# A change to a kernel

A Trainium2 kernel in Tile for eight cores. Each change is traced through the code before it is run; then its result is given, and at the end why.

## The inputs

From the reference program:

~~~python
kernel_name = 'mk_rec_standalone_d1_rec_r8_ec5f32'
_drawn_inputs = setup_float32
def setup_float32(seed: int=0):
    np.random.seed(seed)
    _w = jnp.asarray
    def _rec_inputs():
        import jax
        import jax.numpy as jnp
        _rk = jax.random.key(0)
        r_x0 = jax.random.bernoulli(jax.random.fold_in(_rk, 1), 1e-05, (1024, 12500)).astype(jnp.float32)
        r_x1 = jax.random.bernoulli(jax.random.fold_in(_rk, 2), 2e-05, (1024, 6250)).astype(jnp.float32)
        r_x2 = jax.random.bernoulli(jax.random.fold_in(_rk, 3), 5e-05, (1024, 2500)).astype(jnp.float32)
        r_x3 = jax.random.bernoulli(jax.random.fold_in(_rk, 4), 0.0001, (1024, 1250)).astype(jnp.float32)
        r_x4 = jax.random.bernoulli(jax.random.fold_in(_rk, 5), 0.0002, (1024, 625)).astype(jnp.float32)
        r_x5 = jax.random.bernoulli(jax.random.fold_in(_rk, 6), 0.0005, (1024, 250)).astype(jnp.float32)
        r_x6 = jax.random.bernoulli(jax.random.fold_in(_rk, 7), 0.001, (1024, 1000)).astype(jnp.float32)
        r_x7 = jax.random.bernoulli(jax.random.fold_in(_rk, 8), 0.002, (1024, 500)).astype(jnp.float32)
        r_x8 = jax.random.bernoulli(jax.random.fold_in(_rk, 9), 0.005, (1024, 200)).astype(jnp.float32)
        r_x9 = jax.random.bernoulli(jax.random.fold_in(_rk, 10), 0.01, (1024, 100)).astype(jnp.float32)
        return (r_x0, r_x1, r_x2, r_x3, r_x4, r_x5, r_x6, r_x7, r_x8, r_x9)
    r_x0, r_x1, r_x2, r_x3, r_x4, r_x5, r_x6, r_x7, r_x8, r_x9 = _rec_inputs()
    def _L0_rec_setup():
        import jax, jax.numpy as jnp
        import numpy as np
        VOCABS = [12500, 6250, 2500, 1250, 625, 250, 1000, 500, 200, 100]
        BATCH = 1024
        EMB_DIM = 64
        key = jax.random.key(0)
        inp = {}
        for i, v in enumerate(VOCABS):
            key, k_idx, k_w = jax.random.split(key, 3)
            idx = jax.random.randint(k_idx, (BATCH,), 0, v)
            inp[f'x{i}'] = jax.nn.one_hot(idx, v, dtype=jnp.float32)
            inp[f'w{i}'] = jax.random.normal(k_w, (v, EMB_DIM), dtype=jnp.float32) * 0.05
        return inp
    _L0_rec_all = _L0_rec_setup()
    _L0_rec_in = {k: v for k, v in _L0_rec_all.items() if k in ('w0', 'w1', 'w2', 'w3', 'w4', 'w5', 'w6', 'w7', 'w8', 'w9')}
    del _L0_rec_all
    return {'r_x0': r_x0, 'r_x1': r_x1, 'r_x2': r_x2, 'r_x3': r_x3, 'r_x4': r_x4, 'r_x5': r_x5, 'r_x6': r_x6, 'r_x7': r_x7, 'r_x8': r_x8, 'r_x9': r_x9, 'L0_rec_w0': _L0_rec_in['w0'], 'L0_rec_w1': _L0_rec_in['w1'], 'L0_rec_w2': _L0_rec_in['w2'], 'L0_rec_w3': _L0_rec_in['w3'], 'L0_rec_w4': _L0_rec_in['w4'], 'L0_rec_w5': _L0_rec_in['w5'], 'L0_rec_w6': _L0_rec_in['w6'], 'L0_rec_w7': _L0_rec_in['w7'], 'L0_rec_w8': _L0_rec_in['w8'], 'L0_rec_w9': _L0_rec_in['w9']}
def setup_float32(seed=0):
    import zlib
    import numpy as np
    out = dict(_drawn_inputs(seed))
    spreads = {}
    factors = {}
    for name, (base, spread) in spreads.items():
        noise = np.random.default_rng([zlib.crc32(name.encode()), seed]).standard_normal(out[name].shape)
        drawn = base * np.exp(spread * noise) if base else spread * noise
        out[name] = jnp.asarray(drawn.astype(out[name].dtype))
    for name, factor in factors.items():
        out[name] = (out[name] * factor).astype(out[name].dtype)
    return out
def setup_inputs():
    return {k: jnp.asarray(v).astype(jnp.bfloat16) for k, v in setup_float32(0).items()}
~~~

## The kernel

This version passes the check below.

~~~python
import numpy as np
from concourse import bass, mybir
from concourse.libnrt import PhysicalAddress, get_dma_mask_from_physical, logical_to_physical_core_id
BF = mybir.dt.bfloat16
F32 = mybir.dt.float32
U32 = mybir.dt.uint32
ET = mybir.EngineType
ACTF = mybir.ActivationFunctionType
ALU = mybir.AluOpType
V = [12500, 6250, 2500, 1250, 625, 250, 1000, 500, 200, 100]
NH = 8
XW = 896
NXT = 4
NPS = 3
END = 1000
def input_shard_spec():
    return {}
class Part:
    def __init__(self, table, off, g0, starts, width, lo=0, hi=None):
        self.t, self.off, self.g0, self.starts, self.width = table, off, g0, starts, width
        self.lo, self.hi = lo, hi
def plan(rank):
    if rank == 0:
        segs = [(0, 5), (320, 5)]
        parts = [(0, 0, 0, [9940 + 640 * g for g in range(4)], 640)]
    elif rank <= 5:
        segs = [(0, 4), (256, 4), (512, 5)]
        base, wd, t = {1: (0, 828, 0), 2: (3312, 828, 0), 3: (6624, 829, 0), 4: (0, 782, 1), 5: (3122, 782, 1)}[rank]
        parts = [(t, 0, 0, [base + wd * g for g in range(4)], wd)]
    elif rank == 6:
        segs = [(0, 5), (320, 5), (640, 4)]
        parts = [
            (2, 0, 0, [0, 620, 1240, 1860], 640),
            (7, 640, 0, [0, 248], 256),
            (8, 640, 2, [0], 256),
            (9, 640, 3, [0], 100),
        ]
    else:
        segs = [(0, 5), (320, 5), (640, 4)]
        parts = [
            (3, 0, 0, [0, 310, 620, 930], 320),
            (4, 320, 0, [0, 310], 320),
            (5, 320, 2, [0], 256),
            (6, 640, 0, [0, 248, 496, 744], 256),
        ]
    return segs, parts
SLOTS = {
    6: [(2, [(0, 0, 128), (1, 0, 128)]), (7, [(2, 0, 64)]), (8, [(2, 64, 32)]), (9, [(2, 96, 32)])],
    7: [(3, [(0, 0, 128)]), (4, [(1, 0, 64)]), (5, [(1, 64, 32)]), (6, [(2, 0, 128)])],
}
SENDS = {6: [(0, 1, 192), (1, 3, 512)], 7: [(0, 4, 256)]}
def x_loads(rank, h):
    segs, parts = plan(rank)
    out = []
    for t, off, g0, starts, wd in parts:
        stride = starts[1] - starts[0] if len(starts) > 1 else 0
        groups = [(g0, starts, wd)]
        if h == NH - 1 and starts[-1] + wd > V[t]:
            groups = [(g0, starts[:-1], wd)] if len(starts) > 1 else []
            groups.append((g0 + len(starts) - 1, starts[-1:], V[t] - starts[-1]))
        for gg, ss, ww in groups:
            mine = [i for i, (c, n) in enumerate(segs) if c < off + ww and off < c + 64 * n]
            cuts = [[i] for i in mine]
            if rank == 6 and 0 < h < NH - 1:
                cuts = [mine]
            for cut in cuts:
                a = max(off, segs[cut[0]][0])
                c, n = segs[cut[-1]]
                b = min(off + ww, c + 64 * n)
                out.append((cut, t, a, gg, len(ss), stride, ss[0] + a - off, b - a))
    return out
def x_pads(rank, h):
    segs, _ = plan(rank)
    width = segs[-1][0] + 64 * segs[-1][1]
    holes = []
    for g in range(4):
        cov = sorted((a, a + wd) for _, _, a, gg, ng, _, _, wd in x_loads(rank, h) if gg <= g < gg + ng)
        at = 0
        for a, b in cov + [(width, width)]:
            if a > at:
                holes.append([g, 1, at, a])
            at = max(at, b)
    if {(a, b) for _, _, a, b in holes} and all((0, 1) and sum(1 for q in holes if q[2:] == p[2:]) == 4 for p in holes):
        return [[0, 4, a, b] for a, b in sorted({(a, b) for _, _, a, b in holes})]
    return holes
def w_plan(rank):
    segs, parts = plan(rank)
    loads, zeroed = [], set()
    for t, off, g0, starts, wd in parts:
        for si, (c, n) in enumerate(segs):
            if not (c < off + wd and off < c + 64 * n):
                continue
            run, lo = 2 * n, c - off
            if len(starts) < 4:
                zeroed.add(si)
            todo = []
            for g, s in enumerate(starts):
                dup = max(0, min(starts[g - 1] + wd, V[t]) - s - lo) if g else 0
                rows = min(V[t] - s - lo, 32 * run)
                assert dup % run == 0
                if dup or rows < 32 * run:
                    zeroed.add(si)
                todo.append((dup // run, rows // run, rows % run))
            g = 0
            while g < len(starts):
                e = g
                while e < len(starts) and todo[e][:2] == todo[g][:2]:
                    e += 1
                r0, r1, _ = todo[g]
                d = starts[1] - starts[0] if len(starts) > 1 else 0
                if (r0, r1) == (0, 32):
                    loads.append((si, g0 + g, e - g, 0, 32, t, starts[g] + lo, d, run))
                elif r1 > r0:
                    for k in range(g, e):
                        loads.append((si, g0 + k, 1, r0, r1 - r0, t, starts[k] + lo + r0 * run, 0, run))
                for k in range(g, e):
                    if todo[k][2]:
                        loads.append((si, g0 + k, 1, r1, 1, t, starts[k] + lo + r1 * run, 0, todo[k][2]))
                g = e
    return loads, zeroed
def phys_of(logical, node):
    return PhysicalAddress.from_phys(logical_to_physical_core_id(logical, node, trn_type="TRN2"), node_id=node)
class Track:
    def __init__(self, engines, sems):
        self.e, self.s = engines, sems
        self.n = {k: 0 for k in engines}
        self.seen = {k: {} for k in engines}
        self.wr, self.rd = {}, {}
    def wait(self, eng, token, **kw):
        sem, val, name = token
        if self.seen[eng].get(name, 0) < val:
            self.e[eng].wait_ge(sem, val, **kw)
            self.seen[eng][name] = val
    def mark(self, key, token):
        self.wr.setdefault(key, []).append(token)
    def need(self, eng, reads, writes, strict=False):
        toks = []
        for k in reads:
            toks += self.wr.get(k, [])
        for k in writes:
            toks += [t for t in self.wr.get(k, []) + self.rd.get(k, []) if strict or t[2] != eng]
        best = {}
        for t in toks:
            if t[2] == eng == "pe":
                continue
            if t[1] > best.get(t[2], (None, 0, None))[1]:
                best[t[2]] = t
        for t in best.values():
            self.wait(eng, t)
    def op(self, eng, fn, reads=(), writes=(), more=False):
        self.need(eng, reads, writes)
        inst = fn()
        self.n[eng] += 1
        inst.then_inc(self.s[eng], 1)
        tok = (self.s[eng], self.n[eng], eng)
        for k in writes:
            if more:
                self.wr.setdefault(k, []).append(tok)
            else:
                self.wr[k] = [tok]
                self.rd[k] = []
        for k in reads:
            self.rd.setdefault(k, []).append(tok)
        return tok
    def close(self):
        for k, e in self.e.items():
            left = END - self.n[k]
            assert left > 0
            e.drain().then_inc(self.s[k], left)
def kernel(tc, ins, outs):
    nc = tc.nc
    xs = [ins[f"r_x{i}"] for i in range(10)]
    ws = [ins[f"L0_rec_w{i}"] for i in range(10)]
    out = outs[0]
    eye_dram = nc.inline_tensor(np.eye(128).astype(mybir.dt.np(BF)), name="eyes")
    def dram(t, offset, pattern):
        return bass.AP(t.tensor if hasattr(t, "tensor") else t, offset, pattern)
    import contextlib
    with contextlib.ExitStack() as st:
        pool = st.enter_context(tc.sbuf_pool(name="sb", bufs=1))
        pps = st.enter_context(tc.psum_pool(name="pps", bufs=1))
        x = [pool.tile([128, 4 * XW], BF, name=f"x{h}") for h in range(NH)]
        w = pool.tile([128, 14 * 128], BF, name="w")
        wm = pool.tile([128, 3 * 640], BF, name="wm")
        w2 = pool.tile([128, 14 * 128], BF, name="wsq")
        xt = [pool.tile([128, 14 * 128], F32, name=f"xt{i}") for i in range(NXT)]
        x2 = [pool.tile([128, 14 * 256], BF, name=f"xsq{i}") for i in range(NXT)]
        eye = pool.tile([128, 128], BF, name="eye")
        raw = [pool.tile([128, 384], BF, name=f"raw{b}") for b in range(NH)]
        stg = [pool.tile([128, 896], BF, name=f"stg{b}") for b in range(NH)]
        ot = [pool.tile([128, 704], BF, name=f"ot{b}") for b in range(NH)]
        tq = [pool.tile([128, 192], F32, name=f"tq{i}") for i in range(2)]
        ps = [pps.tile([128, 1024], F32, name=f"ps{i}") for i in range(NPS)]
        red = pps.tile([128, 1024], F32, name="red")
        E = {"sp": nc.sync, "act": nc.scalar, "pool": nc.gpsimd, "dve": nc.vector, "pe": nc.tensor}
        S = {k: tc.alloc_semaphore(f"s_{k}", fresh=True) for k in E}
        sx = {(h, s): tc.alloc_semaphore(f"sx{h}_{s}", fresh=True) for h in range(NH) for s in range(3)}
        sw = [tc.alloc_semaphore(f"sw{s}", fresh=True) for s in range(3)]
        swp = [tc.alloc_semaphore(f"swp{s}", fresh=True) for s in range(3)]
        se = tc.alloc_semaphore("se", fresh=True)
        ssend = tc.alloc_semaphore("ssend", fresh=True)
        srecv = [tc.alloc_semaphore(f"srecv{b}", fresh=True) for b in range(NH)]
        everything = [t[:] for t in [*x, w, wm, w2, *xt, *x2, eye, *raw, *stg, *tq, *ps, red]]
        done = {(S[k], END): list(everything) for k in E}
        with tc.tile_critical(name="all", done=done):
            for arm in nc.switch_core_id(engines=list(E.values()), n=256):
                rank = arm.logical % 8
                T = Track(E, S)
                segs, _ = plan(rank)
                ns = len(segs)
                j0s = [sum(n for _, n in segs[:i]) for i in range(ns)]
                slots = SLOTS.get(rank, [(None, [(i, 0, 128) for i in range(ns)])])
                nsl = len(slots)
                loads, zeroed = w_plan(rank)
                wcount = [[0, 0, 0], [0, 0, 0]]
                def wcols(si, rows):
                    a = j0s[si] * 128
                    return slice(a, a + rows * 64)
                for si in sorted(zeroed):
                    sl = wcols(si, 2 * segs[si][1])
                    T.op("pool", lambda: nc.gpsimd.memset(w[:, sl].bitcast(U32), 0), writes=[("w", si)])
                def load_w(l, eng):
                    si, g0, ng, r0, nr, t, row, d, rows = l
                    run = 2 * segs[si][1]
                    dst = w[32 * g0 + r0 : 32 * (g0 + ng - 1) + r0 + nr, wcols(si, rows)]
                    T.need(eng, [], [("w", si)] if si in zeroed else [], strict=True)
                    T.e[eng].dma_start(
                        out=dst,
                        in_=dram(ws[t], row * 64, [[d * 64, ng], [run * 64, nr], [1, rows * 64]]),
                    ).then_inc((swp if eng == "pool" else sw)[si], 16)
                    wcount[eng == "pool"][si] += 16
                split = (len(loads) + 1) // 2 if rank >= 6 else len(loads)
                for l in loads[:split]:
                    load_w(l, "act")
                ahead = 5
                def pad(h, eng):
                    for g, ng, a, b in x_pads(rank, h):
                        p0, np_ = 32 * g, 32 * ng
                        if a % 2:
                            v = x[h][:].rearrange("p (k c) -> p k c", k=4)[p0 : p0 + np_, :, a : a + 1]
                            T.op(eng, lambda: T.e[eng].memset(v, 0.0), writes=[("xp", h)], more=True)
                            a += 1
                        if b > a:
                            v = x[h][:].bitcast(U32).rearrange("p (k c) -> p k c", k=4)[p0 : p0 + np_, :, a // 2 : b // 2]
                            T.op(eng, lambda: T.e[eng].memset(v, 0), writes=[("xp", h)], more=True)
                order = []
                def load_x(h):
                    T.need("sp", [("xp", h)], [])
                    x3 = x[h][:].rearrange("p (k c) -> p k c", k=4)
                    loads_h = x_loads(rank, h)
                    for first in sorted({cut[0] for cut, *_ in loads_h}):
                        if len(order) >= ahead:
                            T.wait("sp", order[-ahead])
                        sem, name, n = sx[h, first], f"sx{h}_{first}", 0
                        for cut, t, a, g0, ng, d, c, wd in loads_h:
                            if cut[0] == first:
                                nc.sync.dma_start(
                                    out=x3[32 * g0 : 32 * (g0 + ng), :, a : a + wd],
                                    in_=dram(xs[t], h * 128 * V[t] + c, [[d, ng], [V[t], 128], [1, wd]]),
                                ).then_inc(sem, 16)
                                n += 16
                                segs_here = cut
                        order.append((sem, n, name))
                        for s in segs_here:
                            T.wr[("x", h, s)] = [order[-1]] + T.wr.get(("xp", h), [])
                pad(0, "dve")
                pad(1, "dve")
                if rank >= 6:
                    T.op("pool", lambda: nc.gpsimd.memset(wm[:].bitcast(U32), 0), writes=["wm"])
                    T.wait("pool", (S["pool"], T.n["pool"], "pool"))
                for h in range(NH):
                    if h > 1:
                        pad(h, "pool" if rank >= 6 and h % 2 == 0 else "dve")
                    load_x(h)
                    if h == 0:
                        for l in loads[split:]:
                            load_w(l, "pool")
                if rank >= 6:
                    T.wait("pool", (S["pool"], T.n["pool"], "pool"))
                if rank == 0:
                    nc.scalar.dma_start(out=eye[:], in_=eye_dram[:, :]).then_inc(se, 16)
                    T.wr["eye"] = [(se, 16, "se")]
                for si in range(ns):
                    T.wr[("w", si)] = [(sw[si], wcount[0][si], f"sw{si}"), (swp[si], wcount[1][si], f"swp{si}")]
                if rank == 5:
                    T.op("dve", lambda: nc.vector.memset(w[0:1, wcols(0, 6)], 0.0), writes=[("w", 0)], more=True)
                for si in range(ns):
                    sl = wcols(si, 2 * segs[si][1])
                    T.op("act", lambda: nc.scalar.activation(out=w2[:, sl], in_=w[:, sl], func=ACTF.Square), reads=[("w", si)], writes=[("w2", si)])
                masked = {}
                for i, (_, pieces) in enumerate(slots):
                    if pieces[0][2] < 128:
                        masked[i] = 640 * len(masked)
                def mask_weights():
                    for i, at in masked.items():
                        ((s, p0, np_),) = slots[i][1]
                        n = 128 * segs[s][1]
                        o = wm[p0 : p0 + np_, at : at + n]
                        T.op("dve", lambda: nc.vector.tensor_copy(out=o, in_=w[p0 : p0 + np_, wcols(s, 2 * segs[s][1])]), reads=[("w", s)], writes=["wm"], more=True)
                def transpose(h, s):
                    c, n = segs[s]
                    src = x[h][:].bitcast(F32).rearrange("p (k c) -> p k c", k=4)[:, :, c // 2 : c // 2 + 32 * n]
                    src = src.rearrange("p k (r j) -> p j k r", r=32)
                    dst = xt[h % NXT][:, j0s[s] * 128 : (j0s[s] + n) * 128]
                    T.op("dve", lambda: nc.vector.transpose(out=dst, in_=src), reads=[("x", h, s)], writes=[("xt", h % NXT, s)])
                def square(h, s, eng, a, b, part):
                    lo = j0s[s] * 256
                    o = x2[h % NXT][:, lo + a : lo + b]
                    i = xt[h % NXT][:].bitcast(BF)[:, lo + a : lo + b]
                    fn = {
                        "act": lambda: nc.scalar.activation(out=o, in_=i, func=ACTF.Square),
                        "dve": lambda: nc.vector.tensor_tensor(out=o, in0=i, in1=i, op=ALU.mult),
                        "pool": lambda: nc.gpsimd.tensor_tensor(out=o, in0=i, in1=i, op=ALU.mult),
                    }[eng]
                    T.op(eng, fn, reads=[("xt", h % NXT, s)], writes=[("x2", h % NXT, s, part)])
                def view(t, s):
                    return t.rearrange("p (j r two) -> p j r two", two=2, r=128)
                def products(h):
                    p = ps[h % NPS]
                    xv = view(xt[h % NXT][:].bitcast(BF), 0)
                    for i, (_, pieces) in enumerate(slots):
                        o = p[:, 512 - 64 * (nsl - i) : 512 - 64 * (nsl - i) + 64]
                        total = sum(2 * segs[s][1] for s, _, _ in pieces)
                        at = 0
                        for s, p0, np_ in pieces:
                            def go():
                                nonlocal at
                                for j in range(j0s[s], j0s[s] + segs[s][1]):
                                    for par in range(2):
                                        c = (j - j0s[s] if i in masked else j) * 128 + par * 64
                                        m = nc.tensor.matmul(
                                            o,
                                            lhsT=xv[:, j, :, par],
                                            rhs=wm[:, masked[i] + c : masked[i] + c + 64] if i in masked else w[:, c : c + 64],
                                            start=at == 0,
                                            stop=at == total - 1,
                                        )
                                        at += 1
                                return m
                            T.op("pe", go, reads=[("xt", h % NXT, s), "wm" if i in masked else ("w", s)], writes=[("ps", h % NPS)], more=at > 0 or i > 0)
                def squares(h, order):
                    p = ps[h % NPS]
                    xv = view(x2[h % NXT][:], 0)
                    total = sum(2 * n for _, n in segs)
                    at = 0
                    for s in order:
                        def go():
                            nonlocal at
                            for j in range(j0s[s], j0s[s] + segs[s][1]):
                                for par in range(2):
                                    m = nc.tensor.matmul(
                                        p[:, 512:576],
                                        lhsT=xv[:, j, :, par],
                                        rhs=w2[:, j * 128 + par * 64 : j * 128 + par * 64 + 64],
                                        start=at == 0,
                                        stop=at == total - 1,
                                    )
                                    at += 1
                            return m
                        T.op(
                            "pe", go,
                            reads=[("x2", h % NXT, s, q) for q in range(2)] + [("w2", s)],
                            writes=[("ps", h % NPS)], more=True,
                        )
                def finish_step(h):
                    n = 64 * (nsl + 1)
                    src = ps[h % NPS][:, 576 - n : 576]
                    if rank == 0:
                        T.op("act", lambda: nc.scalar.activation(out=stg[h][:, 0:128], in_=src, func=ACTF.Copy), reads=[("ps", h % NPS)], writes=[("stg", h)])
                    else:
                        T.op("act", lambda: nc.scalar.activation(out=raw[h][:, 0:n], in_=src, func=ACTF.Copy), reads=[("ps", h % NPS)], writes=[("raw", h)])
                root = phys_of(arm.logical - rank, arm.node_id_4)
                def mask_from(phys):
                    return get_dma_mask_from_physical(phys % 128, root.phys)
                def ndma(r):
                    return bin(mask_from(phys_of(arm.logical - rank + r, arm.node_id_4).phys)).count("1")
                nsent = 0
                def send(h):
                    nonlocal nsent
                    T.need("pool", [("raw", h)], [])
                    mask = mask_from(int(arm))
                    def go(o, i):
                        nonlocal nsent
                        nc.gpsimd.remote_dma(o, i, srecv[h], ssend, root.pnc, root.rid, mask)
                        nsent += bin(mask).count("1")
                    if rank < 6:
                        go(stg[h][:, rank * 128 : rank * 128 + 128], raw[h][:, 0:128])
                    else:
                        for s0, n, col in SENDS[rank]:
                            go(ot[h][:, col : col + 64 * n], raw[h][:, 64 * s0 : 64 * (s0 + n)])
                        q = 768 + 64 * (rank - 6)
                        go(stg[h][:, q : q + 64], raw[h][:, 64 * nsl : 64 * nsl + 64])
                def reduce_block(b):
                    t, sg, o = tq[b % 2], stg[b], ot[b]
                    T.need("pe", [("stg", b), "eye"], ["rT"])
                    total = sum(ndma(r) * (1 if r < 6 else 1 + len(SENDS[r])) for r in range(1, 8))
                    nc.tensor.wait_ge(srecv[b], total, synchronizes=[nc.tensor.lower_ap(sg[:]), nc.tensor.lower_ap(o[:])])
                    def acc(c0, srcs):
                        for i, (m, a, n) in enumerate(srcs):
                            r = nc.tensor.matmul(red[:, c0 + a : c0 + a + n], lhsT=eye[:], rhs=m, start=i == 0, stop=i == len(srcs) - 1)
                        return r
                    def sums():
                        acc(0, [(sg[:, 128 * r : 128 * r + 64], 0, 64) for r in range(6)] + [(o[:, 192 + 64 * i : 256 + 64 * i], 0, 64) for i in range(8)])
                        return acc(64, [(sg[:, 128 * r + 64 : 128 * r + 128], 0, 64) for r in range(6)] + [(sg[:, 768 + 64 * i : 832 + 64 * i], 0, 64) for i in range(2)])
                    def big():
                        acc(512, [(sg[:, 128 * r : 128 * r + 64], 0, 64) for r in range(4)])
                        return acc(576, [(sg[:, 128 * r : 128 * r + 64], 0, 64) for r in (4, 5)])
                    T.op("pe", sums, writes=["rT"])
                    T.op("pe", big, writes=["rE"])
                    T.op("dve", lambda: nc.vector.tensor_copy(out=t[:, 0:128], in_=red[:, 0:128]), reads=["rT"], writes=[("tq", b % 2)])
                    e = T.op("act", lambda: nc.scalar.activation(out=o[:, 64:192], in_=red[:, 512:640], func=ACTF.Copy), reads=["rE"], writes=[("oe", b)])
                    T.op("dve", lambda: nc.vector.scalar_tensor_tensor(
                        out=t[:, 128:192], in0=t[:, 0:64], scalar=0.5, in1=t[:, 0:64], op0=ALU.mult, op1=ALU.mult,
                    ), reads=[("tq", b % 2)], writes=[("tq2", b % 2)])
                    f = T.op("dve", lambda: nc.vector.scalar_tensor_tensor(
                        out=o[:, 0:64], in0=t[:, 64:128], scalar=-0.5, in1=t[:, 128:192], op0=ALU.mult, op1=ALU.add,
                    ), reads=[("tq2", b % 2)], writes=[("of", b)])
                    done[(S["act"], e[1])] = [ot[b][:]]
                    done[(S["dve"], f[1])] = [ot[b][:]]
                for h in range(NH):
                    last = h == NH - 1
                    cut = {0: 768, 6: 1024, 7: 1024}.get(rank, 768)
                    width = [256 * n for _, n in segs]
                    transpose(h, 0)
                    square(h, 0, "pool", 0, min(cut, width[0]), 0)
                    transpose(h, 1)
                    square(h, 0, "dve", cut, width[0], 1)
                    square(h, 1, "act", 0, width[1], 0)
                    if ns == 3:
                        transpose(h, 2)
                        if h == 0:
                            mask_weights()
                        half = width[2] // 2 if last else 0
                        if last:
                            square(h, 2, "dve", 0, half, 1)
                        square(h, 2, "act", half, width[2], 0)
                    if h:
                        finish_step(h - 1)
                        if rank:
                            send(h - 1)
                    products(h)
                    squares(h, [1, 0, 2][:ns] if ns == 3 else [1, 0])
                    if rank == 0 and h in (4, 6, 7):
                        reduce_block({4: 0, 6: 1, 7: 2}[h])
                finish_step(NH - 1)
                if rank:
                    send(NH - 1)
                    nc.gpsimd.wait_ge(ssend, nsent)
                else:
                    for b in range(3, NH):
                        reduce_block(b)
                T.close()
        for arm in tc.SwitchCoreId([ET.SP], n=256):
            if arm.logical % 8 == 0:
                for b in range(NH):
                    nc.sync.dma_start(
                        out=dram(out, 128 * b * 704, [[704, 4], [4 * 704, 32], [1, 704]]), in_=ot[b][:]
                    )
~~~

## The check

Each version is built for the chip and then run in the instruction-level simulator with its race detector on. The run must end, and the outputs must be finite and agree with the reference within bounds. A version can fail by a data race, a semaphore race, a deadlock, NaN or inf, wrong values, a read of memory that it has not written, or a refusal by the build. The simulator fills memory that was never written with NaN and refuses most reads of bytes that still belong to an earlier tile. Tile gives a tile its slot at its first write; tiles of one tag take their slots in the order in which the code first writes them, while other ready work may be reordered; a deadlock over slots is found when the kernel is built.

## Change 1, to the kernel above

~~~diff
--- before.py
+++ after.py
@@ -85,39 +85,32 @@
     return holes
 def w_plan(rank):
     segs, parts = plan(rank)
-    loads, zeroed = [], set()
+    loads, zeroed, masks = [], set(), {}
     for t, off, g0, starts, wd in parts:
         for si, (c, n) in enumerate(segs):
             if not (c < off + wd and off < c + 64 * n):
                 continue
             run, lo = 2 * n, c - off
-            if len(starts) < 4:
+            d = starts[1] - starts[0] if len(starts) > 1 else 0
+            full = [g for g, s in enumerate(starts) if s + lo + 32 * run <= V[t]]
+            if len(starts) < 4 or len(full) < len(starts):
                 zeroed.add(si)
-            todo = []
-            for g, s in enumerate(starts):
-                dup = max(0, min(starts[g - 1] + wd, V[t]) - s - lo) if g else 0
-                rows = min(V[t] - s - lo, 32 * run)
+            if full:
+                loads.append((si, 32 * g0, 32 * len(full), t, starts[0] + lo, d, len(full), run))
+            for g in range(len(full), len(starts)):
+                first = starts[g] + lo
+                rows = V[t] - first
+                p = 32 * (g0 + g)
+                if rows >= run:
+                    loads.append((si, p, rows // run, t, first, 0, 1, run))
+                if rows % run:
+                    loads.append((si, p + rows // run, 1, t, first + rows // run * run, 0, 1, rows % run))
+            for g in range(1, len(starts)):
+                dup = max(0, min(starts[g - 1] + wd, V[t]) - starts[g] - lo)
                 assert dup % run == 0
-                if dup or rows < 32 * run:
-                    zeroed.add(si)
-                todo.append((dup // run, rows // run, rows % run))
-            g = 0
-            while g < len(starts):
-                e = g
-                while e < len(starts) and todo[e][:2] == todo[g][:2]:
-                    e += 1
-                r0, r1, _ = todo[g]
-                d = starts[1] - starts[0] if len(starts) > 1 else 0
-                if (r0, r1) == (0, 32):
-                    loads.append((si, g0 + g, e - g, 0, 32, t, starts[g] + lo, d, run))
-                elif r1 > r0:
-                    for k in range(g, e):
-                        loads.append((si, g0 + k, 1, r0, r1 - r0, t, starts[k] + lo + r0 * run, 0, run))
-                for k in range(g, e):
-                    if todo[k][2]:
-                        loads.append((si, g0 + k, 1, r1, 1, t, starts[k] + lo + r1 * run, 0, todo[k][2]))
-                g = e
-    return loads, zeroed
+                if dup:
+                    masks.setdefault(si, []).append((32 * (g0 + g), dup // run))
+    return loads, zeroed, masks
 def phys_of(logical, node):
     return PhysicalAddress.from_phys(logical_to_physical_core_id(logical, node, trn_type="TRN2"), node_id=node)
 class Track:
@@ -182,6 +175,8 @@
         x = [pool.tile([128, 4 * XW], BF, name=f"x{h}") for h in range(NH)]
         w = pool.tile([128, 14 * 128], BF, name="w")
         wm = pool.tile([128, 3 * 640], BF, name="wm")
+        msk = pool.tile([128, 4], F32, name="msk")
+        dummy = pool.tile([128, 256], BF, name="dummy")
         w2 = pool.tile([128, 14 * 128], BF, name="wsq")
         xt = [pool.tile([128, 14 * 128], F32, name=f"xt{i}") for i in range(NXT)]
         x2 = [pool.tile([128, 14 * 256], BF, name=f"xsq{i}") for i in range(NXT)]
@@ -200,7 +195,7 @@
         se = tc.alloc_semaphore("se", fresh=True)
         ssend = tc.alloc_semaphore("ssend", fresh=True)
         srecv = [tc.alloc_semaphore(f"srecv{b}", fresh=True) for b in range(NH)]
-        everything = [t[:] for t in [*x, w, wm, w2, *xt, *x2, eye, *raw, *stg, *tq, *ps, red]]
+        everything = [t[:] for t in [*x, w, wm, msk, dummy, w2, *xt, *x2, eye, *raw, *stg, *tq, *ps, red]]
         done = {(S[k], END): list(everything) for k in E}
         with tc.tile_critical(name="all", done=done):
             for arm in nc.switch_core_id(engines=list(E.values()), n=256):
@@ -211,7 +206,7 @@
                 j0s = [sum(n for _, n in segs[:i]) for i in range(ns)]
                 slots = SLOTS.get(rank, [(None, [(i, 0, 128) for i in range(ns)])])
                 nsl = len(slots)
-                loads, zeroed = w_plan(rank)
+                loads, zeroed, masks = w_plan(rank)
                 wcount = [[0, 0, 0], [0, 0, 0]]
                 def wcols(si, rows):
                     a = j0s[si] * 128
@@ -220,16 +215,14 @@
                     sl = wcols(si, 2 * segs[si][1])
                     T.op("pool", lambda: nc.gpsimd.memset(w[:, sl].bitcast(U32), 0), writes=[("w", si)])
                 def load_w(l, eng):
-                    si, g0, ng, r0, nr, t, row, d, rows = l
-                    run = 2 * segs[si][1]
-                    dst = w[32 * g0 + r0 : 32 * (g0 + ng - 1) + r0 + nr, wcols(si, rows)]
+                    si, p0, np_, t, row, d, ng, rows = l
                     T.need(eng, [], [("w", si)] if si in zeroed else [], strict=True)
                     T.e[eng].dma_start(
-                        out=dst,
-                        in_=dram(ws[t], row * 64, [[d * 64, ng], [run * 64, nr], [1, rows * 64]]),
+                        out=w[p0 : p0 + np_, wcols(si, rows)],
+                        in_=dram(ws[t], row * 64, [[d * 64, ng], [rows * 64, np_ // ng], [1, rows * 64]]),
                     ).then_inc((swp if eng == "pool" else sw)[si], 16)
                     wcount[eng == "pool"][si] += 16
-                split = (len(loads) + 1) // 2 if rank >= 6 else len(loads)
+                split = (len(loads) + 2) // 2 if rank >= 6 else len(loads)
                 for l in loads[:split]:
                     load_w(l, "act")
                 ahead = 5
@@ -263,8 +256,19 @@
                         order.append((sem, n, name))
                         for s in segs_here:
                             T.wr[("x", h, s)] = [order[-1]] + T.wr.get(("xp", h), [])
+                T.op("dve", lambda: nc.vector.memset(dummy[:].bitcast(U32), 0), writes=["dummy"])
+                def warm():
+                    for i in range(15):
+                        m = nc.tensor.matmul(red[:, 0:256], lhsT=dummy[:, 0:128], rhs=dummy[:], start=True, stop=True)
+                    return m
+                T.op("pe", warm, reads=["dummy"], writes=["rT"])
                 pad(0, "dve")
                 pad(1, "dve")
+                if masks:
+                    T.op("dve", lambda: nc.vector.memset(msk[:], 1.0), writes=["msk"])
+                    for si, drops in masks.items():
+                        for p0, np_ in drops:
+                            T.op("dve", lambda: nc.vector.memset(msk[p0 : p0 + np_, si : si + 1], 0.0), writes=["msk"], more=True)
                 if rank >= 6:
                     T.op("pool", lambda: nc.gpsimd.memset(wm[:].bitcast(U32), 0), writes=["wm"])
                     T.wait("pool", (S["pool"], T.n["pool"], "pool"))
@@ -286,17 +290,28 @@
                     T.op("dve", lambda: nc.vector.memset(w[0:1, wcols(0, 6)], 0.0), writes=[("w", 0)], more=True)
                 for si in range(ns):
                     sl = wcols(si, 2 * segs[si][1])
-                    T.op("act", lambda: nc.scalar.activation(out=w2[:, sl], in_=w[:, sl], func=ACTF.Square), reads=[("w", si)], writes=[("w2", si)])
+                    m = dict(scale=msk[:, si : si + 1]) if si in masks else {}
+                    T.op("act", lambda: nc.scalar.activation(out=w2[:, sl], in_=w[:, sl], func=ACTF.Square, **m), reads=[("w", si), "msk"], writes=[("w2", si)])
+                def mask_mul(o, si, p0, np_):
+                    i = w[p0 : p0 + np_, wcols(si, 2 * segs[si][1])]
+                    if si in masks:
+                        return nc.vector.tensor_scalar(out=o, in0=i, scalar1=msk[p0 : p0 + np_, si : si + 1], scalar2=None, op0=ALU.mult)
+                    return nc.vector.tensor_copy(out=o, in_=i)
                 masked = {}
                 for i, (_, pieces) in enumerate(slots):
                     if pieces[0][2] < 128:
                         masked[i] = 640 * len(masked)
-                def mask_weights():
+                shared = {slots[i][1][0][0] for i in masked}
+                def mask_weights(s):
+                    if s in masks and s not in shared:
+                        T.op("dve", lambda: mask_mul(w[:, wcols(s, 2 * segs[s][1])], s, 0, 128), reads=[("w2", s), "msk"], writes=[("w", s)], more=True)
                     for i, at in masked.items():
-                        ((s, p0, np_),) = slots[i][1]
+                        if slots[i][1][0][0] != s:
+                            continue
+                        ((_, p0, np_),) = slots[i][1]
                         n = 128 * segs[s][1]
                         o = wm[p0 : p0 + np_, at : at + n]
-                        T.op("dve", lambda: nc.vector.tensor_copy(out=o, in_=w[p0 : p0 + np_, wcols(s, 2 * segs[s][1])]), reads=[("w", s)], writes=["wm"], more=True)
+                        T.op("dve", lambda: mask_mul(o, s, p0, np_), reads=[("w", s), "msk"], writes=["wm"], more=True)
                 def transpose(h, s):
                     c, n = segs[s]
                     src = x[h][:].bitcast(F32).rearrange("p (k c) -> p k c", k=4)[:, :, c // 2 : c // 2 + 32 * n]
@@ -315,16 +330,18 @@
                     T.op(eng, fn, reads=[("xt", h % NXT, s)], writes=[("x2", h % NXT, s, part)])
                 def view(t, s):
                     return t.rearrange("p (j r two) -> p j r two", two=2, r=128)
-                def products(h):
+                started = {}
+                def products(h, which):
                     p = ps[h % NPS]
                     xv = view(xt[h % NXT][:].bitcast(BF), 0)
-                    for i, (_, pieces) in enumerate(slots):
-                        o = p[:, 512 - 64 * (nsl - i) : 512 - 64 * (nsl - i) + 64]
-                        total = sum(2 * segs[s][1] for s, _, _ in pieces)
-                        at = 0
-                        for s, p0, np_ in pieces:
+                    for s in which:
+                        for i, (_, pieces) in enumerate(slots):
+                            if s not in [q[0] for q in pieces]:
+                                continue
+                            o = p[:, 512 - 64 * (nsl - i) : 512 - 64 * (nsl - i) + 64]
+                            total = sum(2 * segs[q][1] for q, _, _ in pieces)
                             def go():
-                                nonlocal at
+                                at = started.get((h, i), 0)
                                 for j in range(j0s[s], j0s[s] + segs[s][1]):
                                     for par in range(2):
                                         c = (j - j0s[s] if i in masked else j) * 128 + par * 64
@@ -336,8 +353,12 @@
                                             stop=at == total - 1,
                                         )
                                         at += 1
+                                started[h, i] = at
                                 return m
-                            T.op("pe", go, reads=[("xt", h % NXT, s), "wm" if i in masked else ("w", s)], writes=[("ps", h % NPS)], more=at > 0 or i > 0)
+                            T.op(
+                                "pe", go, reads=[("xt", h % NXT, s), "wm" if i in masked else ("w", s)],
+                                writes=[("ps", h % NPS)], more=any(k[0] == h for k in started),
+                            )
                 def squares(h, order):
                     p = ps[h % NPS]
                     xv = view(x2[h % NXT][:], 0)
@@ -421,27 +442,32 @@
                     last = h == NH - 1
                     cut = {0: 768, 6: 1024, 7: 1024}.get(rank, 768)
                     width = [256 * n for _, n in segs]
-                    transpose(h, 0)
+                    def prepare(s):
+                        transpose(h, s)
+                        if h == 0:
+                            mask_weights(s)
+                    prepare(0)
                     square(h, 0, "pool", 0, min(cut, width[0]), 0)
-                    transpose(h, 1)
+                    prepare(1)
                     square(h, 0, "dve", cut, width[0], 1)
                     square(h, 1, "act", 0, width[1], 0)
+                    products(h, [0, 1] if ns == 3 else [0])
+                    if h:
+                        squares(h - 1, [1, 0, 2][:ns] if ns == 3 else [1, 0])
                     if ns == 3:
-                        transpose(h, 2)
-                        if h == 0:
-                            mask_weights()
+                        prepare(2)
                         half = width[2] // 2 if last else 0
                         if last:
                             square(h, 2, "dve", 0, half, 1)
                         square(h, 2, "act", half, width[2], 0)
+                    products(h, [ns - 1])
                     if h:
                         finish_step(h - 1)
                         if rank:
                             send(h - 1)
-                    products(h)
-                    squares(h, [1, 0, 2][:ns] if ns == 3 else [1, 0])
-                    if rank == 0 and h in (4, 6, 7):
-                        reduce_block({4: 0, 6: 1, 7: 2}[h])
+                    if rank == 0 and h in (5, 6, 7):
+                        reduce_block(h - 5)
+                squares(NH - 1, [1, 0, 2] if ns == 3 else [1, 0])
                 finish_step(NH - 1)
                 if rank:
                     send(NH - 1)
~~~

### Trace

1. The hunks, in diff order.
- `w_plan`: whole groups go in one load with their overlap rows; short groups are cut; `masks` is a third result; `zeroed` shrinks.
- New tiles `msk` [128,4] F32 and `dummy` [128,256] BF, both listed in `everything`.
- `load_w` takes new tuples; `split` becomes `(len + 2) // 2`.
- `warm`: 15 matmuls into `red[:, 0:256]`; memsets of `dummy` and `msk` on dve.
- The `w2` Square takes `scale=msk`; `mask_mul` and `mask_weights(s)` write `w` in place or `wm`.
- `products(h, which)` is split by segment, with `started`.
- Main loop: `squares(h-1)` moves between the parts of `products(h)`; blocks 0, 1, 2 are reduced at h = 5, 6, 7; a last `squares(NH - 1)` is added.

2. Does every partition of `w` get written, and no row come from outside a table? Ranks 0 to 4 have all groups full. Rank 0's last is 11860+320+320 = 12500, and rank 3's is 9111+512+320 = 9943. Each is one 128-partition load.
- Rank 5, segment 2: 5468+512+320 = 6300 > 6250, so `full` = [0,1,2] on partitions 0..95. Group 3 has 270 rows, run 10, partitions 96..122. Segment 2 is in `zeroed`, so 123..127 are zero.
- Rank 6: segments 0 and 1 are full (1860+640 = 2500). Segment 2: table 7 fills 0..31, then 252 rows give partitions 32..62 and 4 rows on 63 from row 496; table 8 fills 64..88; table 9 fills 96..107 and 4 rows on 108. It is zeroed first.
- Rank 7: segments 0 and 2 are full (930+320 = 1250, 744+256 = 1000). Segment 1: 0..31, then 315 rows as 32..62 plus 5 rows on 63, then 64..88; zeroed.
The destinations are disjoint, and `T.need(eng, [], [("w", si)]..., strict=True)` puts the zeroing first.

3. Is the source shape right? A full load has `[[d*64, ng], [rows*64, np_ // ng], [1, rows*64]]`; rank 6 segment 0 gives 4 × 32 × 640 elements, against 128 partitions × `wcols(0,10)` = 640. A remainder load gives 1 × 1 × 256 against `wcols(2,4)` = 256. Both match.

4. Do the semaphore totals survive the split? Rank 6 has 8 loads: 5 on act (`sw` 16, 16, 48) and 3 on pool (`swp[2]` 48). Rank 7 has 6: 4 and 2. `T.wr[("w", si)]` waits for the full totals in `wcount`, so no partial DMA count is trusted. A zero total is dropped by `t[1] > best.get(..., (None, 0, None))[1]`.

5. Are overlap rows counted twice? Rank 6 segment 0: 20 rows / 10 = 2 partitions at 32, 64, 96. Segment 1: 20 − 320 < 0, none. Segment 2: 8/8 = 1 at 32. Rank 7: one each at 32, 64, 96 for segments 0 and 2, and one at 32 for segment 1. These are the rows that the old code left zero. For the squares, `scale=msk[:, si:si+1]` gives Square(0·w) = 0; the Trainium skill's ScalarE page allows a [128,1] scale. For the products, rank 6 has `shared` = {2}: segment 0 is masked in place, segment 2 through `wm`, and segment 1 needs nothing. Rank 7 has `shared` = {1}: segments 0 and 2 in place, 1 through `wm`. Every mask is applied to both paths. Rank 5's own six duplicate rows stay with its unchanged memset.

6. Who writes `msk` before it is read? The memset to 1.0 covers all four columns and the later ones zero pieces. Readers name `"msk"`, and `need` takes read tokens even from the same engine, so act and dve both wait for the last memset. On ranks without masks the key is empty and the tile is unread. The memset to 1.0 and the first partial one overlap on one engine with no wait: is this a write race? The Trainium skill calls the VectorE queue strict FIFO, and its held rule makes an output in another start quadrant wait for earlier Vector instructions; the first partial starts at 32 against 0, the next at 64, then 96. In segment order rank 6 returns to 32 and rank 7 goes 96, 32, 32, 64, 96; where the start quadrant repeats, the two touch different columns, and the full memset is already finished.

7. Does the in-place multiply race with Square's read of `w`? It reads `("w2", s)`, written by that Square, and writes `("w", s)`, so it also waits on the act read and the DMA sum that is not zero. With `more=True` its token joins `("w", s)`, which `products` reads. Input and output are identical ranges, not shifted ones, so elements are read before being replaced. The scalar is fp32 and starts on the same partition as `in0` (0, 64 or 96). The `wm` pieces wait for pool's memset through `writes=["wm"]`, and `products` waits on `"wm"`. For rank 6 these are written in `prepare(2)` before `products(0, [2])`; for rank 7 in `prepare(1)` before `products(0, [0, 1])`.

8. Can that wait cycle? dve at h = 0 waits for act's `w2`, which waits for weight DMAs and dve's earlier `msk` memsets. Act issues its weight loads before those Squares; pool issues its own after pads and memsets that wait on nothing later. No edge returns to dve's multiply.

9. `warm`: reads `dummy` after the dve memset; 256 fp32 is 1 KiB, inside bank 0 of `red`. Each matmul has start and stop. Only PE touches `red` until `reduce_block`, whose first matmul restarts the bank, in program order on PE. It closes.

10. Splitting `products`: a `start` clears bits over the whole 2 KiB bank, per the Trainium skill's PSUM page, so can an open group lose its sum? Ranks 0 to 5 have one slot: `started[(h,0)]` goes, for rank 1, 0→8→16→26, with a single start and stop at 25. Rank 6: slot 0 takes 10+10 and stops in segment 1, then slots 1, 2, 3 run one after another. Rank 7: slot 0, then 1, 2, then 3. No group opens while another in bank 0 is open. The interposed `squares(h-1)` writes columns 512:576, bank 1, of another tile.

11. PSUM reuse: `more` is evaluated before `go`, so the first call of each h gets False, having waited on the act reads. For h = 3, `ps[0]` waits for `finish_step(0)`, emitted at h = 1. `squares(2)` is then emitted in iteration 3 under key `("ps", 2)`, before `finish_step(2)`, which therefore waits on its token. The last trip: `squares(7)` precedes `finish_step(7)`. No bank is shared with an active reader.

12. `x2` and `xt` reuse: the square at h = 4 needs `squares(0)`, emitted at h = 1; the transpose at h = 4 needs `products(0)`. `squares(6)` in iteration 7 reads `x2[2]` while iteration 7 writes `x2[3]`. Both parts of segment 2 at h = 7 are named by `q in range(2)`. It closes.

13. Reduction: block 0 at h = 5 needs `stg[0]`, finished at h = 1; blocks 1 and 2 follow, then `range(3, NH)`, so all eight run once. Senders never wait for rank 0, so a wait on `srecv[b]` cannot close a loop.

14. Weighing: no fault was found. The riskiest new access is the in-place multiply of `w`, closed by `reads=[("w2", s), "msk"], writes=[("w", s)], more=True`; the overlapping `msk` memsets are next, resting on VectorE order alone. The forecast is a pass.

Verdict before the run: it passes the check (chance of passing: 87 in 100).

### Result

The version failed with a data race.

~~~text
concourse.bass_interp.WorkerRaceCondition: Worker process crashed during simulation: 7 (exit code 1), 8 (exit code 1)
Worker 7 raised bass_rust.RaceCondition: Single-core race (core 6)
WRITE(msk_110) without proper synchronization with prior op WRITE(msk_110) which is DVE instruction #4, but this WRITE is only synchronized with DVE instructions through #0.
Prior Instruction I-186 : DVE Memset out=[dt.float32@msk_110_set:[[4, 128], [1, 4]]] mode=Const constant=1065353216  update:S[s_dve]++1 layer=timed_kernel
Current Instruction I-187 : DVE Memset out=[dt.float32@msk_110_set+128:[[4, 2], [1, 1]]] mode=Const constant=0  update:S[s_dve]++1 layer=timed_kernel
Prior Instruction Traceback:
File "kernel.py", line 268, in kernel
T.op("dve", lambda: nc.vector.memset(msk[:], 1.0), writes=["msk"])
File "kernel.py", line 145, in op
inst = fn()
File "kernel.py", line 268, in <lambda>
T.op("dve", lambda: nc.vector.memset(msk[:], 1.0), writes=["msk"])
Current Instruction Traceback:
File "kernel.py", line 271, in kernel
T.op("dve", lambda: nc.vector.memset(msk[p0 : p0 + np_, si : si + 1], 0.0), writes=["msk"], more=True)
File "kernel.py", line 145, in op
inst = fn()
File "kernel.py", line 271, in <lambda>
T.op("dve", lambda: nc.vector.memset(msk[p0 : p0 + np_, si : si + 1], 0.0), writes=["msk"], more=True)
~~~

## Trying a fix

The message names two memsets on core 6. The prior one, DVE #4, fills `msk[:]` with 1.0. The current one, at offset 128 = 32·4, zeroes two partitions of column 0, the first drop of rank 6. #4 recounts as `dummy`, `pad(0, "dve")`, `pad(1, "dve")`, `msk`. `need` leaves out a same-engine write token, so no wait is issued and the synchronization stands at #0. The change added both lines; step 6 of the trace saw the overlap but accepted engine order as enough. Worker 8's text is absent; it is likely rank 7, the other arm with masks. A repair must order every zeroing after the full memset. One wait before the loop does so; the drops are disjoint. The later `wm` and in-place `w` writes already wait on their earlier writers.

~~~diff
--- before.py
+++ after.py
@@ -267,4 +267,5 @@
                 if masks:
                     T.op("dve", lambda: nc.vector.memset(msk[:], 1.0), writes=["msk"])
+                    T.wait("dve", (S["dve"], T.n["dve"], "dve"))
                     for si, drops in masks.items():
                         for p0, np_ in drops:
~~~

The wait reaches the count that the full memset itself posts, so every partial memset follows it. It adds no increment and no space, and it depends only on earlier DVE work, so it cannot close a cycle. Readers still wait for the last `msk` token. The remaining risk is a fault hidden behind this early stop, in the in-place multiply, the split products or the warm matmuls. The trace's recount of these holds, so a pass is likely. Chance of passing: 88 in 100.

The patched version passed the check.

The run confirms that one wait on dve's own count, after the full memset, removes the reported race, and that nothing hidden behind it fails the check; the patched version was not run on a chip. It cures the fault for the check and keeps the whole change.

## Why change 1 failed

The rule that decides the case: the detector wants a wait or an explicit drain between overlapping writes of two dve instructions, and queue order does not replace it. Before the change there was no `msk`, so these lines had no overlap to order.

The result on a chip is probably unharmed. By the held rule of step 6, an output starting in another quadrant than the last output holds the instruction until earlier Vector instructions finish, and the first partial memset starts in quadrant 1 after quadrant 0. That rule is stated as a model.

On a chip. Only the checker objects to this; by the code and the pages no harm to the result on a chip follows (not run).

The trace in hindsight. Step 6 found the exact pair and closed it wrongly: "The memset to 1.0 and the first partial one overlap on one engine with no wait: is this a write race?" was answered with FIFO order and the held rule. That argues for the chip, while the check includes the race detector. The step noted that `need` keeps same-engine read tokens but did not quote the filter of its next loop, `if strict or t[2] != eng`. The code waits on dve's own earlier writes before dve reads them, a visible sign that program order on dve was not being treated as enough. Step 14 repeated the error: it named the overlapping `msk` memsets as "resting on VectorE order alone" and still forecast a pass. Step 8 has a slip on which nothing turns: pool issues its weight loads at `h == 0`, before its own pads at h = 2, 4 and 6, not after them. The recounts of loads, `sw` and `swp` totals, overlap partitions and PSUM groups in steps 2 to 5 and 10 agree with the code, and the patched version, which leaves those lines as they were, passed.

To carry over. When a change adds overlapping writes of one tile on dve, such as a full memset followed by partial ones, through a tracker like `T.op`, check whether the write path drops same-engine tokens. An order that the VectorE queue provides does not count as a wait for this detector.
